# A change to a kernel

A Trainium2 kernel in raw Bass. Each change is traced through the code before it is run; then its result is given, and at the end why.

## The inputs

The reference program's inputs, by name, type and shape:

~~~text
x: float32 [1250, 1024]
src: int32 [20000]
dst: int32 [20000]
edge_weight: float32 [20000]
L0_gnn_wenc: float32 [500, 1024]
L0_gnn_benc: float32 [500]
L0_gnn_wdec: float32 [1024, 500]
L0_gnn_bdec: float32 [1024]
L0_gnn_conv_weight: float32 [500, 500]
L0_gnn_lin_weight: float32 [500, 500]
L0_ffn_rhs: float32 [1024, 1024]
L1_gnn_W1: float32 [1024, 512]
L1_gnn_b1: float32 [512]
L1_gnn_Wg: float32 [4, 1024, 1]
L1_gnn_bg: float32 [4, 1]
L1_ffn_W_r: float32 [1024, 1024]
L1_ffn_W_k: float32 [1024, 1024]
L1_ffn_W_v: float32 [1024, 1024]
L1_ffn_mu_r: float32 [1024]
L1_ffn_mu_k: float32 [1024]
~~~

## The kernel

This version passes the check below. Parts that the changes do not touch are left out, as marked.

~~~python
from contextlib import ExitStack
import concourse.bass as bass
from concourse import mybir
F32 = mybir.dt.float32
BF16 = mybir.dt.bfloat16
F32R = mybir.dt.float32r
I32 = mybir.dt.int32
I16 = mybir.dt.int16
ALU = mybir.AluOpType
ACT = mybir.ActivationFunctionType
AX = mybir.AxisListType
N, D, E = 1250, 1024, 20000
TN = 125
NT = N // TN
CH = E // TN
EMB = 500
MB = EMB // TN
KD = D // 128
H = 512
STEPS = 4
W = 22
NWIN = -(-N // W)
PADN = 1275
HALF = 512
MAGIC = float(3 << 22)
EPS = 1e-5
COLS = [(0, 418), (418, 416), (834, 416)]
RING = 5
PARTS = 3 * NT
SLOTS = 4
DENSE = 3 * MB * KD + NT * MB
EARLY = 4
LN_AT = {t: 4 + 4 * (t - EARLY) for t in range(EARLY, NT)}
UNROLLED = 28
STAGED = 5
GROUPS = [(0, 4), (4, 4), (8, 2)]
HALVES = 2
HT = NT // HALVES
HN = HT * TN
BLOCKS = 3 * KD
HP = HN + 1
HGROUPS = [(0, 314), (314, 312)]
REAL = [(0, 314), (314, 311)]
OPERAND = [0, 1, 1, 0]
MIX_AT = {5: (0, 1, 2, 3), 6: (4, 5, 6), 7: (7,)}
STORES = [(0, 4), (4, 6), (6, 8)]
ARENA = 52360
SPLIT = 35744
def group_end(n):
    return KD * min(n + 1, 12) + MB * max(n + 1 - 12, 0)
def tiles_for(n):
    return -(-n // TN)
def build(nc, x, src, dst, edge_w, wenc_t, benc, wdec_t, bdec, conv, lin_t, rhs, W1, b1, Wg, bg,
          W_ffn, mu_r, mu_k, out):
    with ExitStack() as ctx:
        def sem(name):
            return ctx.enter_context(nc.semaphore(name))
        def sb(name, shape, dt=F32):
            return ctx.enter_context(nc.sbuf_tensor(name, shape, dt))
# ... lines 60 to 62 left out
        def own(name, off, shape, dt=F32R):
            return nc.alloc_sbuf_tensor_at(name, shape, dt, offset=arena_base + 4 * off)
        def aligned(off):
            return -(-off // 8) * 8
        def at(off, n, rows=TN):
            if off + n <= SPLIT:
                return arena_low[0:rows, off:off + n]
            return arena_high[0:rows, off - SPLIT:off - SPLIT + n]
        def tiles(off, a, b, rows=TN):
            return at(off, a * b, rows).rearrange("p (a b) -> p a b", b=b)
        edges = tiles(0, 2 * NT, PADN)
        counts = edges[:, NT:2 * NT, :]
        X = tiles(0, NT, D)
        o_tail = NT * D
        assert PADN >= N + W
        raw2 = [at(o_tail + b * D, D, 128) for b in range(2)]
        xT = tiles(o_tail, KD, TN, 128)
        o_a = aligned(2 * NT * PADN)
        xlnT = tiles(o_a, KD, N, 128)
        h2 = tiles(o_a, NT, EMB)
        qT = at(o_a, NT * KD * TN // 2, 128).bitcast(BF16).rearrange("p (t k n) -> p t k n", t=NT, k=KD)
        counts16 = at(NT * PADN, NT * N // 2).bitcast(I16).rearrange("p (s n) -> p s n", n=N)
        x_staged = tiles(NT * PADN + NT * N // 2, STAGED, D)
        assert NT * PADN + NT * N // 2 + STAGED * D <= o_a
        g_lo = own("g_lo", NT * PADN + NT * N // 2, [128, NT, H])
        g_hi = own("g_hi", o_a, [128, NT, H])
        o_b = aligned(o_a + NT * H)
        houtT = tiles(o_b, MB, N)
        state = own("state", o_b, [128, NT, H], F32)[0:TN]
        o_c = aligned(o_b + NT * H)
        assert o_c == SPLIT
        wenc = tiles(o_c, KD, EMB, 128)
        wdec = tiles(o_c, MB, D)
        w1 = tiles(o_c, KD, H, 128)
        m_scratch = own("m_scratch", o_c, [128, RING, 4 * TN], F32)
        o_hi = aligned(o_c + RING * 4 * TN)
        o_lo = aligned(o_hi + RING * 4 * TN)
        m_hi = own("m_hi", o_hi, [128, RING, 4 * TN])
        m_lo = own("m_lo", o_lo, [128, RING, 4 * TN])
        diag = tiles(o_lo + RING * 4 * TN, NT, TN)
        o_d = o_c + KD * H
        hT = tiles(o_d, MB, N)
        qR = at(o_d, KD * D // 2, 128).bitcast(BF16).rearrange("p (k n) -> p k n", k=KD)
        o_e = aligned(o_d + NT * H)
        xin = [at(o_e + b * D, D) for b in range(2)]
        y = [at(o_e + (2 + b) * D, D) for b in range(2)]
        convw = tiles(o_e, MB, EMB)
        linw = tiles(o_e + 2 * D, MB, EMB)
        raw1 = [at(o_e + b * D, D, 128) for b in range(2)]
        qtile = [at(o_e + b * D // 2, D // 2).bitcast(BF16) for b in range(2)]
        b1_row = at(o_e, H)
        tmp = [at(o_e + D + b * H, H) for b in range(2)]
        o_f = aligned(o_e + 4 * D)
        bdec_row = at(o_f, D)
        rs_row = at(o_f + D, D, 128)
        inv_row = at(o_f + 2 * D, D, 128)
        wg_row = [at(o_f + b * D, D) for b in range(2)]
        deg_sum_rows = at(o_f + 2 * D, N)
        first_counts = at(o_f + 2 * D, N // 2).bitcast(I16)
        def columns(i, k=1):
            return at(o_f + i * CH, k * CH)
        e_int = columns(0, 2).bitcast(I32).rearrange("p (a c) -> p a c", a=2)
        e_f = columns(2, 2).rearrange("p (a c) -> p a c", a=2)
        e_w = columns(4)
        w_part = columns(5, 3).rearrange("p (a c) -> p a c", a=3)
        src_lo, s0, s1, s2, key0, key = (columns(8 + i) for i in range(6))
        base_i = columns(14).bitcast(I32)
        extremes = at(o_d, 2 * CH).rearrange("p (a c) -> p a c", a=2)
        reduced = at(o_d + 2 * CH, 2 * CH).rearrange("p (a c) -> p a c", a=2)
        as_bf16 = at(o_d + 4 * CH, CH // 2).bitcast(BF16)
        hot_words = 252 + NT * W // 2
        o_hot = [o_e + 3 * D, o_e + 3 * D + hot_words, o_f + 15 * CH, o_f + 15 * CH + hot_words]
        assert len(o_hot) == SLOTS and 2 * hot_words <= D and o_hot[3] + hot_words <= ARENA
        lo_hot = [at(o, 252).bitcast(BF16).rearrange("p (a s) -> p a s", a=4) for o in o_hot]
        win_hot = [at(o + 252, NT * W // 2).bitcast(BF16) for o in o_hot]
        w_raw = [own(f"w_raw{b}", o_tail + b * D, [128, D], F32) for b in range(2)]
        o_xop = [aligned(o_tail + 2 * D), o_a]
        x_hi = [own(f"x_hi{b}", o_xop[b], [128, KD, HP]) for b in range(2)]
        x_lo = [own(f"x_lo{b}", aligned(o_xop[b] + KD * HP), [128, KD, HP]) for b in range(2)]
        o_mixed = aligned(o_xop[0] + 2 * KD * HP)
        mixed = [at(o_mixed + b * HP, HP, 128) for b in range(2)]
        o_w = [aligned(NT * PADN + NT * N // 2 + NT * H), aligned(o_f + 2 * D + 2 * HN - D)]
        w_hi = [own(f"w_hi{b}", aligned(o_e + 2 * D) + b * D, [128, D]) for b in range(2)]
        w_lo = [own(f"w_lo{b}", o_w[b], [128, D]) for b in range(2)]
        xl = tiles(o_c, KD, HN + 1, 128)
        gates = tiles(o_c + KD * (HN + 1), KD, HN, 128)
        o_mixt = o_c + KD * (2 * HN + 1)
        mixt = [at(o_mixt + b * HN, HN, 128) for b in range(2)]
        yl = [at(o_f + b * D, D) for b in range(2)]
        turn_banks = [(6, 7), (0, 1)]
        def place(c):
            return c % 2 if c < HT else 0
        prod = [at(o_f + D + b * HN, HN, 128) for b in range(2)]
        assert o_mixed + 2 * HP <= o_w[0] and o_w[0] + D <= o_a
        assert o_xop[1] + 2 * KD * HP <= SPLIT and o_mixt + 2 * HN <= o_e + 2 * D
        assert aligned(o_e + 2 * D) + 2 * D <= o_f and o_w[1] + D <= ARENA
        ident = sb("ident", [128, 128])
        identb = sb("identb", [128, 128], BF16)
        ones = sb("ones", [128, 128])
        iota = sb("iota", [128, NT * W], BF16)
        win_start = sb("win_start", [128, NWIN])
        st = sb("st", [128, 12])
        mv = sb("mv", [128, 2])
        std = sb("std", [128, 1])
        rstd = sb("rstd", [128, 1])
        eps = sb("eps", [128, 1])
        flag = sb("flag", [128, 4])
        npass_i = sb("npass_i", [128, 1], I32)
        benc_c = sb("benc_c", [128, MB])
        deg_c = sb("deg_c", [128, NT])
        dis_c = sb("dis_c", [128, NT])
        amax = sb("amax", [128, 1])
        lscale = sb("lscale", [128, NT])
        linv = sb("linv", [128, NT])
        magic = sb("magic", [128, 2])
        dot_a = sb("dot_a", [128, NT])
        dot_b = sb("dot_b", [128, NT])
        bias_b = sb("bias_b", [128, STEPS * NT])
        bg_row = sb("bg_row", [128, STEPS])
        mu = sb("mu", [128, 4, KD])
        ps = ctx.enter_context(nc.psum_tensor("ps", [128, 8, HALF], F32))
        def bank(i, n=HALF, rows=TN, o=0):
            return ps[0:rows, i, o:o + n]
        def tile_of(a, t):
            return a[:, bass.ds(t, 1), :].rearrange("p a d -> p (a d)")
        ld_edges, ld_enc, ld_conv, ld_lin, ld_dec = (sem("ld_edges"), sem("ld_enc"), sem("ld_conv"),
                                                       sem("ld_lin"), sem("ld_dec"))
# ... lines 190 to 213 left out
        bias_set, diag_set, a_row, tanh_out = sem("bias_set"), sem("diag_set"), sem("a_row"), sem("tanh_out")
        m_set, hi_set, lo_set, g_hi_set, g_lo_set = (sem("m_set"), sem("hi_set"), sem("lo_set"), sem("g_hi_set"),
                                                     sem("g_lo_set"))
        slot_free, g_mm, g_out, x3_ready = sem("slot_free"), sem("g_mm"), sem("g_out"), sem("x3_ready")
        mu_set, part_mix, mix_set, x_hi_set, x_lo_set = (sem("mu_set"), sem("part_mix"), sem("mix_set"),
                                                         sem("x_hi_set"), sem("x_lo_set"))
        half_turned, half_copied, col_set = sem("half_turned"), sem("half_copied"), sem("col_set")
        zero_col = sem("zero_col")
        w_hi_set, w_lo_set, block_mm = sem("w_hi_set"), sem("w_lo_set"), sem("block_mm")
# ... lines 223 to 230 left out
        NG = 12 + NT + 12
        NM = STEPS * PARTS
# ... lines 233 to 283 left out
            def load_weights(half, first):
                with sp.Fori(first, BLOCKS - 1, 2) as i:
                    for b in range(2):
                        sp.wait_ge(w_lo_set, half * BLOCKS + i + b - 1)
                        sp.dma_start(w_raw[b][:], W_ffn[bass.ds(i + b, 1)].rearrange("a p m -> p (a m)")
                                     ).then_inc(ld_block[b], 16)
            def store(half, d0, d1):
                sp.wait_ge(y_out, 2 * (half * KD + d1))
                nodes, columns = slice(half * HT, (half + 1) * HT), slice(d0 * 128, d1 * 128)
                sp.dma_start(out_t[:, nodes, columns], X[:, nodes, columns]).then_inc(stored, 16)
# ... lines 294 to 300 left out
        def _(pool):
# ... lines 302 to 353 left out
            def low_part(k, p):
                m = slice(0, part_list[p][2] * TN)
                pool.wait_ge(hi_set, k * PARTS + p + 1)
                pool.tensor_tensor(m_lo[0:TN, p % RING, m], m_scratch[0:TN, p % RING, m],
                                   m_hi[0:TN, p % RING, m].bitcast(F32), ALU.subtract).then_inc(lo_set, 1)
            def low_weights(i, b):
                pool.wait_ge(w_hi_set, i + 1)
                pool.tensor_tensor(w_lo[b][:], w_raw[b][:], w_hi[b][:].bitcast(F32), ALU.subtract).then_inc(w_lo_set, 1)
            def add_state(t):
                pool.wait_ge(g_out, (STEPS - 1) * NT + t + 1)
                pool.tensor_tensor(X[:, t, H:D], X[:, t, H:D], state[:, t, :], ALU.add).then_inc(x3_ready, 1)
            with pool.Fori(0, STEPS - 1) as k:
# ... lines 366 to 379 left out
        def _(dve):
            def variance(xt, n):
                dve.bn_stats(st[0:TN, 0:6], xt[:, 0:HALF]).then_inc(ln_step, 1)
                dve.bn_stats(st[0:TN, 6:12], xt[:, HALF:D]).then_inc(ln_step, 1)
                dve.wait_ge(ln_step, n * 3 + 2)
                dve.bn_aggr(mv[0:TN, :], st[0:TN, :]).then_inc(ln_var, 1)
            def inverse_deviation(n):
                dve.wait_ge(ln_std, n + 1)
                dve.reciprocal(rstd[0:TN, :], std[0:TN, :]).then_inc(ln_step, 1)
                dve.wait_ge(ln_step, n * 3 + 3)
            def stats(xt, n):
                variance(xt, n)
                inverse_deviation(n)
            def normalise(dst_ap, xt):
                dve.tensor_scalar(dst_ap, xt, mv[0:TN, 0:1], rstd[0:TN, :],
                                  ALU.subtract, ALU.mult).then_inc(ln_out, 1)
            dve.wait_ge(consts, 10)
            count = [0]
            def then(ins):
                count[0] += 1
                ins.then_inc(prep, 1)
                dve.wait_ge(prep, count[0])
# ... lines 402 to 436 left out
            def hots(c, b):
                dve.tensor_scalar(lo_hot[b][:, 3, 0:TN], iota[0:TN, 0:TN], src_lo[:, bass.ds(c, 1)], None,
                                  ALU.is_equal).then_inc(plain_ready, 1)
                dve.tensor_scalar(win_hot[b], iota[0:TN, :], key[:, bass.ds(c, 1)], None,
                                  ALU.is_equal).then_inc(hot_ready, 1)
            start_regs = [dve.alloc_register(f"start{b}") for b in range(SLOTS)]
            def windows_of(c, n):
                dve.reg_load(start_regs[0:n], base_i[0:1, bass.ds(c, n)])
                return [dve.snap(r, min_val=0, max_val=N - 1) for r in start_regs[0:n]]
            def add_chunk(start, b, i, first=False):
                dve.wait_ge(chunk_sum, i + 1)
                if not first:
                    dve.wait_ge(chunk_added, i)
                window = edges[:, :, bass.ds(start, W)]
                dve.tensor_tensor(window, bank(4 + b, 2 * NT * W).rearrange("p (a w) -> p a w", w=W),
                                  window, ALU.add).then_inc(chunk_added, 1)
            def set_window(j):
                in_pass = [0]
                def step(ins):
                    in_pass[0] += 1
                    ins.then_inc(window_set, 1)
                    dve.wait_ge(window_set, j * 9 + in_pass[0])
# ... lines 459 to 468 left out
            def first_chunks(j):
                for c in range(SLOTS):
                    hots(c, c)
                add_chunk(windows_of(0, 1)[0], 0, j * CH, first=True)
            def other_chunks(j, c0):
                with dve.Fori(c0, CH - SLOTS + 1, SLOTS) as c:
                    starts = windows_of(c - SLOTS + 1, SLOTS)
                    for b in range(SLOTS):
                        hots(c + b, b)
                        add_chunk(starts[b], (b + 1) % SLOTS, j * CH + c + b - SLOTS + 1)
                starts = windows_of(CH - SLOTS + 1, SLOTS - 1)
                for c in range(CH - SLOTS + 1, CH):
                    add_chunk(starts[c - (CH - SLOTS + 1)], c % SLOTS, j * CH + c)
                dve.wait_ge(chunk_added, j * CH + CH)
# ... lines 483 to 513 left out
            dve.wait_ge(deg_sum, 1)
            dve.tensor_scalar(deg_c[0:TN, :], bank(4, NT), 1.0, None, ALU.max).then_inc(deg_col, 1)
            dve.wait_ge(deg_root, 1)
            dve.reciprocal(dis_c[0:TN, :], deg_c[0:TN, :]).then_inc(dis_set, 1)
# ... lines 518 to 528 left out
            for t in range(NT):
                xt = X[:, t, :]
                dve.wait_ge(xb_ready, t + 1)
                for h in range(2):
                    dve.wait_ge(dec_mm, 2 * t + h + 1)
                    col = slice(h * HALF, (h + 1) * HALF)
                    xb = x_staged[:, t, col] if t < STAGED else xt[:, col]
                    dve.tensor_tensor(xt[:, col], bank(2 * (t % 2) + h), xb, ALU.add).then_inc(dec_out, 1)
                dve.wait_ge(dec_out, 2 * t + 2)
# ... lines 538 to 549 left out
            def dot_products(gt, k, t):
                for i, (dot, junk) in enumerate(((dot_a, tmp[0]), (dot_b, tmp[1]))):
                    dve.tensor_tensor_reduce(junk, gt, wg_row[k % 2][:, i * H:(i + 1) * H], 1.0, 0.0,
                                             ALU.mult, ALU.add, dot[0:TN, t:t + 1]).then_inc(dots, 1)
# ... lines 554 to 572 left out
            def graph_input(t):
                if t == 0:
                    dve.wait_ge(ld_wg[0], 16)
                    dve.wait_ge(ld_b1, 16)
                dve.wait_ge(g0_mm, t + 1)
                dve.tensor_tensor(state[:, t, :], bank(4), b1_row, ALU.add).then_inc(g0_out, 1)
                dve.wait_ge(g0_out, t + 1)
                dve.wait_ge(x2_ready, 2 * min(t + 3, NT))
                dve.wait_ge(dots, 2 * t)
                dot_products(state[:, t, :], 0, t)
# ... lines 583 to 589 left out
            def bias_and_diag(k, t0, cnt):
                dve.wait_ge(dots, 2 * (NT * k + t0 + cnt))
                dve.tensor_scalar(bias_b[0:TN, k * NT + t0:k * NT + t0 + cnt], dot_b[0:TN, t0:t0 + cnt], bg_row[0:TN, k:k + 1], None,
                                  ALU.add).then_inc(bias_set, 1)
                for t in range(t0, t0 + cnt):
                    dve.tensor_scalar(diag[:, t, :], ident[0:TN, 0:TN], dot_a[0:TN, t:t + 1], None,
                                      ALU.mult).then_inc(diag_set, 1)
            def matrix_part(k, p):
                g, t0, cnt, s = part_list[p]
                dve.wait_ge(tanh_out, k * PARTS + p + 1)
                m = m_scratch[0:TN, p % RING, 0:cnt * TN]
                dve.tensor_tensor(m, m, counts16[:, s, t0 * TN:(t0 + cnt) * TN], ALU.mult).then_inc(m_set, 1)
            def low_state(k, t):
                dve.wait_ge(g_hi_set, k * NT + t + 1)
                dve.scalar_tensor_tensor(g_lo[0:TN, t, :], state[:, t, :], dis_c[0:TN, t:t + 1],
                                         g_hi[0:TN, t, :].bitcast(F32), ALU.mult, ALU.subtract).then_inc(g_lo_set, 1)
            def new_state(k, g):
                t0, cnt = GROUPS[g]
                if k == 0 and g == 0:
                    dve.wait_ge(g0_added, NT)
                for t in range(t0, t0 + cnt):
                    if t < t0 + cnt - 1:
                        dve.wait_ge(g_mm, k * (NT - len(GROUPS)) + t - g + 1)
                    else:
                        dve.wait_ge(slot_free, k * PARTS + (g + 1) * NT)
                    dve.scalar_tensor_tensor(state[:, t, :], bank(t % 5), dis_c[0:TN, t:t + 1], state[:, t, :],
                                             ALU.mult, ALU.add).then_inc(g_out, 1)
            def next_inputs(k, g):
                t0, cnt = GROUPS[g]
                if k + 1 < STEPS:
                    dve.wait_ge(ld_wg[(k + 1) % 2], 16 * ((k + 1) // 2 + 1))
                    for t in range(t0, t0 + cnt):
                        dve.wait_ge(g_out, k * NT + t + 1)
                        dve.wait_ge(dots, 2 * ((k + 1) * NT + t))
                        dot_products(state[:, t, :], k + 1, t)
                    bias_and_diag(k + 1, t0, cnt)
            dve.wait_ge(ld_small, 48)
            for t0, cnt in GROUPS:
                bias_and_diag(0, t0, cnt)
            for k in range(STEPS):
                for p in range(PARTS):
                    if p < NT:
                        low_state(k, p)
                    matrix_part(k, p)
                    if p == RING - 1 and k:
                        new_state(k - 1, 2)
                        next_inputs(k - 1, 2)
                    if p == NT + RING - 1:
                        new_state(k, 0)
                        next_inputs(k, 0)
                    if p == 2 * NT + RING - 1:
                        new_state(k, 1)
                next_inputs(k, 1)
            dve.tensor_scalar(mu[:, 2:4, :], mu[:, 0:2, :], -1.0, 1.0, ALU.mult, ALU.add).then_inc(mu_set, 1)
            def last_norm(c):
                dve.wait_ge(x3_ready, c + 1)
                stats(X[:, c, :], c + 3 * NT)
                before = c - 1 if c < HT else c
                if before > 0:
                    dve.wait_ge(half_turned, 2 * before)
                normalise(yl[place(c)], X[:, c, :])
            def mix(m):
                which, k = m // KD % 2, m % KD
                dve.wait_ge(part_mix, m + 1)
                if m >= 2:
                    dve.wait_ge(x_lo_set, m - 1)
                dve.scalar_tensor_tensor(mixed[m % 2][:, 0:HN], xl[:, k, 1:HN + 1], mu[:, which, k:k + 1], mixt[m % 2],
                                         ALU.mult, ALU.add).then_inc(mix_set, 1)
            def low_mix(m):
                k, b = m % KD, OPERAND[m // KD]
                dve.wait_ge(x_hi_set, m + 1)
                dve.tensor_tensor(x_lo[b][:, k, :], mixed[m % 2], x_hi[b][:, k, :].bitcast(F32),
                                  ALU.subtract).then_inc(x_lo_set, 1)
            def low_act(j):
                d, (c0, cn), b = j // 2 % KD, HGROUPS[j % 2], j // (2 * KD)
                dve.wait_ge(act_hi_set, j + 1)
                dve.tensor_tensor(x_lo[b][:, d, c0:c0 + cn], mixed[j % 2][:, 0:cn],
                                  x_hi[b][:, d, c0:c0 + cn].bitcast(F32), ALU.subtract).then_inc(act_lo_set, 1)
            def add_back(n):
                half, d = divmod(n, KD)
                dve.wait_ge(turned_back, n + 1)
                col = slice(d * 128, (d + 1) * 128)
                for t0, cnt, b in ((0, 4, 4), (4, HT - 4, 5)):
                    xt = X[:, half * HT + t0:half * HT + t0 + cnt, col]
                    dve.tensor_tensor(xt, xt, bank(b, cnt * 128).rearrange("p (t f) -> p t f", t=cnt),
                                      ALU.add).then_inc(y_out, 1)
            for c in range(HT):
                last_norm(c)
                if c == 0:
                    new_state(STEPS - 1, 2)
            dve.wait_ge(slot_free, NM)
            dve.wait_ge(lo_set, NM)
            dve.memset(xl[:, :, 0:1], 0.0).then_inc(col_set, 1)
            for b in range(2):
                dve.memset(mixed[b][:, HN:HP], 0.0).then_inc(zero_col, 1)
            for m in range(KD):
                mix(m)
                if m:
                    low_mix(m - 1)
            low_mix(KD - 1)
            for half in range(HALVES):
                base = half * BLOCKS
                for d in range(KD):
                    m = (2 * half + 1) * KD + d
                    mix(m)
                    low_mix(m)
                    if half and d == 0:
                        add_back(KD - 1)
                first = half * 2 * KD
                for j in range(first, first + 2 * KD):
                    dve.wait_ge(relu_set, j + 1)
                    relu = mixed[j % 2][:, 0:HGROUPS[j % 2][1]]
                    dve.tensor_tensor(relu, relu, relu, ALU.mult).then_inc(act_set, 1)
                    if j > first:
                        low_act(j - 1)
                low_act(first + 2 * KD - 1)
                for d in range(KD):
                    n = half * KD + d
                    if half == 0 and d < HT:
                        last_norm(HT + d)
                    if half == 0:
                        for k in MIX_AT.get(d, ()):
# ... lines 712 to 727 left out
        def _(act):
            def root(n):
                act.wait_ge(ln_var, n + 1)
                act.activation(std[0:TN, :], mv[0:TN, 1:2], ACT.Sqrt, bias=eps[0:TN, :]).then_inc(ln_std, 1)
            act.wait_ge(consts, 10)
            def turned_copy(t, half, b):
                act.wait_ge(turned, 2 * t + half + 1)
                act.activation(xlnT[:, 4 * half:4 * half + 4, t * TN:(t + 1) * TN],
                               bank(b, 4 * TN, 128).rearrange("p (k n) -> p k n", k=4),
                               ACT.Copy).then_inc(turned_out, 1)
            for t in range(EARLY):
                root(t)
                for half in range(2):
                    turned_copy(t, half, 2 * (t % 2) + half)
            def weigh(c, b, i):
                act.wait_ge(plain_ready, i + 1)
                for p in range(2):
                    last = act.activation(lo_hot[b][:, p, 0:TN], lo_hot[b][:, 3, 0:TN], ACT.Copy,
                                          scale=w_part[:, p, bass.ds(c, 1)])
                last.then_inc(part01_ready, 1)
            def group_out(n):
                act.wait_ge(mm, n + 1)
                if n < 12:
                    c0, cn = COLS[n // MB]
                    m = n % MB
                    act.activation(hT[:, m, c0:c0 + cn], bank(n % 3, cn), ACT.Sigmoid,
                                   bias=benc_c[0:TN, m:m + 1]).then_inc(mm_out, 1)
                else:
                    act.activation(h2[:, n - 12, :], bank(n % 3, EMB), ACT.Copy).then_inc(mm_out, 1)
            act.wait_ge(ld_enc, 32)
            n = 0
            for c in range(CH):
                weigh(c, c % SLOTS, c)
                for t, at_chunk in LN_AT.items():
                    if c == at_chunk:
                        root(t)
                    for half in range(2):
                        if c == at_chunk + 3 + half:
                            turned_copy(t, half, 3)
                while n < 12 + NT and group_end(n) * CH <= (c - 2) * DENSE:
                    group_out(n)
                    n += 1
# ... lines 770 to 791 left out
            def round_tile(t):
                b = t % 2
                act.wait_ge(q_step, 3 * t + 3)
                act.activation(y[b], y[b], ACT.Identity, bias=magic[0:TN, 0:1],
                               scale=linv[0:TN, t:t + 1]).then_inc(q_rounded, 1)
                act.wait_ge(q_rounded, 2 * t + 1)
                if t >= 2:
                    act.wait_ge(q_turned, t - 1)
                act.activation(qtile[b], y[b], ACT.Identity, bias=magic[0:TN, 1:2]).then_inc(q_rounded, 1)
            def round_rhs(k):
                act.wait_ge(rmul, k + 1)
                act.activation(raw2[k % 2], raw2[k % 2], ACT.Identity, bias=magic[:, 0:1]).then_inc(rround, 1)
                act.wait_ge(rround, k + 1)
                act.activation(qR[:, k, :], raw2[k % 2], ACT.Identity, bias=magic[:, 1:2]).then_inc(rq, 1)
            def q_copy(t):
                act.wait_ge(q_turned, t + 1)
                turned_q = ps[:, 4, :].bitcast(BF16)[:, 0:KD * 126].rearrange("p (k n) -> p k n", k=KD)
                act.activation(qT[:, t, :, :], turned_q[:, :, 0:TN], ACT.Copy).then_inc(q_copied, 1)
            root(NT)
            for t in range(NT):
                round_tile(t)
                if t + 1 < NT:
                    root(t + NT + 1)
                if t < KD:
                    round_rhs(t)
                q_copy(t)
            def x_copy(t, first=False):
                for half in range(2):
                    if not first:
                        act.wait_ge(g0_mm, t)
                    act.wait_ge(turned, 2 * NT + 2 * t + half + 1)
                    act.activation(xT[:, 4 * half:4 * half + 4, :],
                                   bank(2 + half, 4 * TN, 128).rearrange("p (k n) -> p k n", k=4),
                                   ACT.Copy).then_inc(turned_out, 1)
            act.wait_ge(rq, KD)
            root(2 * NT)
            root(2 * NT + 1)
            x_copy(0, first=True)
            with act.Fori(1, NT - 1) as t:
                root(t + 2 * NT + 1)
                x_copy(t)
            x_copy(NT - 1)
            def high_weights(i):
                if i >= 2:
                    act.wait_ge(block_mm, 2 * (i - 1))
                act.wait_ge(ld_block[i % 2], 16 * (i // 2 + 1))
                act.activation(w_hi[i % 2][:], w_raw[i % 2][:], ACT.Copy).then_inc(w_hi_set, 1)
            def high_part(k, p, first):
                m = slice(0, part_list[p][2] * TN)
                if p >= RING or not first:
                    act.wait_ge(slot_free, k * PARTS + p - RING + 1)
                act.wait_ge(m_set, k * PARTS + p + 1)
                act.activation(m_hi[0:TN, p % RING, m], m_scratch[0:TN, p % RING, m], ACT.Copy).then_inc(hi_set, 1)
            def step(k, first):
                for p, (g, t0, cnt, s) in enumerate(part_list):
                    if g == 0:
                        if not first:
                            act.wait_ge(g_out, k * NT + s - NT + 1)
                            act.wait_ge(slot_free, k * PARTS + s - NT + 1)
                        act.activation(g_hi[0:TN, s, :], state[:, s, :], ACT.Copy,
                                       scale=dis_c[0:TN, s:s + 1]).then_inc(g_hi_set, 1)
                        for i, (first_source, _) in enumerate(GROUPS):
                            if s == first_source:
                                act.wait_ge(bias_set, k * len(GROUPS) + i + 1)
                    if s == 0:
                        act.wait_ge(a_row, k * len(GROUPS) + g + 1)
                    if p >= RING or not first:
                        act.wait_ge(lo_set, k * PARTS + p - RING + 1)
                    act.activation(m_scratch[0:TN, p % RING, 0:cnt * TN], bank(5 + g, cnt * TN), ACT.Tanh,
                                   bias=bias_b[0:TN, k * NT + s:k * NT + s + 1]).then_inc(tanh_out, 1)
                    if p:
                        high_part(k, p - 1, first)
                high_part(k, PARTS - 1, first)
            act.wait_ge(g0_out, NT)
            for k in range(STEPS):
                step(k, k == 0)
                if k == 0:
                    for b in range(2):
                        high_weights(b)
            def half_copy(c):
                j = c % HT
                for i in range(2):
                    act.wait_ge(half_turned, 2 * c + i + 1)
                    act.activation(xl[:, 4 * i:4 * i + 4, 1 + j * TN:1 + (j + 1) * TN],
                                   bank(turn_banks[place(c)][i], 4 * TN, 128).rearrange("p (k n) -> p k n", k=4),
                                   ACT.Copy).then_inc(half_copied, 1)
            def mix_term(m):
                which, k = m // KD % 2, m % KD
                if m >= 2:
                    act.wait_ge(mix_set, m - 1)
                act.activation(mixt[m % 2], xl[:, k, 0:HN], ACT.Copy,
                               scale=mu[:, 2 + which, k:k + 1]).then_inc(part_mix, 1)
            def high_mix(m):
                k, b = m % KD, OPERAND[m // KD]
                act.wait_ge(mix_set, m + 1)
                act.activation(x_hi[b][:, k, :], mixed[m % 2], ACT.Copy).then_inc(x_hi_set, 1)
            root(3 * NT)
            act.wait_ge(slot_free, NM)
            act.wait_ge(lo_set, NM)
            for c in range(HT):
                if c + 1 < HT:
                    root(3 * NT + c + 1)
                half_copy(c)
            act.wait_ge(mu_set, 1)
            act.wait_ge(zero_col, 2)
            act.wait_ge(col_set, 1)
            act.wait_ge(half_copied, 2 * HT)
            for m in range(KD):
                mix_term(m)
                if m:
                    high_mix(m - 1)
            high_mix(KD - 1)
            for half in range(HALVES):
                base = half * BLOCKS
                for d in range(KD):
                    if base + d:
                        high_weights(base + d + 1)
                    mix_term((2 * half + 1) * KD + d)
                    if d == 0:
                        if half == 0:
                            act.wait_ge(x3_ready, NT)
                        else:
                            act.wait_ge(block_mm, 2 * BLOCKS)
                    high_mix((2 * half + 1) * KD + d)
                    for g, (c0, cn) in enumerate(REAL):
                        act.wait_ge(block_mm, 2 * (base + d) + g + 1)
                        act.activation(gates[:, d, c0:c0 + cn], bank(2 * (d % 2) + g, cn, 128),
                                       ACT.Sigmoid).then_inc(gate_set, 1)
                first = half * 2 * KD
                def high_act(j):
                    d, (c0, cn) = j // 2 % KD, HGROUPS[j % 2]
                    act.wait_ge(act_set, j + 1)
                    act.activation(x_hi[half][:, d, c0:c0 + cn], mixed[j % 2][:, 0:cn],
                                   ACT.Copy).then_inc(act_hi_set, 1)
                for j in range(first, first + 2 * KD):
# ... lines 927 to 929 left out
                    if j < first + 2:
                        act.wait_ge(x_lo_set, (2 * half + 2) * KD)
                    else:
                        act.wait_ge(act_lo_set, j - 1)
                    cn = HGROUPS[j % 2][1]
# ... lines 935 to 938 left out
                for d in range(KD):
                    if half == 0 and d < HT:
                        root(3 * NT + HT + d)
                    if base + 2 * KD + d + 1 < HALVES * BLOCKS:
                        high_weights(base + 2 * KD + d + 1)
                    if half == 0:
                        if d == 0:
                            act.wait_ge(mix_set, 2 * KD)
                            act.activation(xl[:, :, 0], xl[:, :, HN], ACT.Copy).then_inc(col_set, 1)
                            act.wait_ge(col_set, 2)
                        if d < HT:
                            half_copy(HT + d)
                        for k in MIX_AT.get(d, ()):
                            if k == 0:
                                act.wait_ge(half_copied, 4 * HT)
                            mix_term(2 * KD + k)
                            high_mix(2 * KD + k)
        @block.tensor
        def _(pe):
            def turn(tile, banks, done):
                for half in range(2):
                    for k in range(4):
                        f = 4 * half + k
                        t = pe.transpose(bank(banks[half], TN, 128, k * TN), tile[:, f * 128:(f + 1) * 128],
                                         ident[0:TN, 0:TN])
                    t.then_inc(done, 1)
            pe.wait_ge(consts, 10)
            for t in range(EARLY):
                b = t % 2
                pe.wait_ge(ln_out, t + 1)
                if t >= 2:
                    pe.wait_ge(turned_out, 2 * t - 2)
                turn(y[b], (2 * b, 2 * b + 1), turned)
            def turn_beside(t, half):
                pe.wait_ge(ln_out, t + 1)
                pe.wait_ge(turned_out, 2 * t + half)
                for k in range(4):
                    f = 4 * half + k
                    last = pe.transpose(bank(3, TN, 128, k * TN), y[0][:, f * 128:(f + 1) * 128], ident[0:TN, 0:TN])
                last.then_inc(turned, 1)
            def chunk_product(b, i):
                pe.wait_ge(part01_ready, i + 1)
                pe.wait_ge(part2_ready, i + 1)
                pe.wait_ge(hot_ready, i + 1)
                for p in range(3):
                    pe.matmul(bank(4 + b, NT * W), lo_hot[b][:, p, 0:TN], win_hot[b],
                              start=(p == 0), stop=(p == 2), skip_group_check=True)
                pe.matmul(bank(4 + b, NT * W, TN, NT * W), lo_hot[b][:, 3, 0:TN], win_hot[b],
                          start=False, stop=True, skip_group_check=True).then_inc(chunk_sum, 1)
            def dense_product(i):
                if i < 12 * KD:
# ... lines 990 to 1032 left out
            def degrees():
                pe.wait_ge(deg_rows, NT - 1)
                for t in range(NT):
                    last = pe.matmul(bank(4, 1, TN, t), deg_sum_rows[:, t * TN:(t + 1) * TN], ones[0:TN, 0:1],
                                     start=True, stop=True, skip_group_check=True)
                last.then_inc(deg_sum, 1)
# ... lines 1039 to 1041 left out
            for m in range(MB):
                for i, (c0, cn) in enumerate(COLS):
                    pe.wait_ge(mm_out, n - 3)
                    for s in range(NT):
                        pe.matmul(bank(n % 4, cn), h2[:, s, m * TN:(m + 1) * TN],
                                  edges[:, s, c0:c0 + cn], start=(s == 0), stop=False)
                    if n == 12 + NT:
                        pe.wait_ge(ld_lin, 16)
                    for k in range(MB):
                        last = pe.matmul(bank(n % 4, cn), linw[:, k, m * TN:(m + 1) * TN], hT[:, k, c0:c0 + cn],
                                         start=False, stop=(k == MB - 1))
                    last.then_inc(mm, 1)
                    n += 1
                    if (m, i) == (1, 0):
                        degrees()
            def turn_q(t):
                pe.wait_ge(q_rounded, 2 * t + 2)
                if t:
                    pe.wait_ge(q_copied, t)
                for f in range(KD):
                    last = pe.transpose(ps[:, 4, :].bitcast(BF16)[:, f * 126:f * 126 + TN],
                                        qtile[t % 2][:, f * 128:(f + 1) * 128], identb[0:TN, 0:TN])
                last.then_inc(q_turned, 1)
# ... lines 1065 to 1076 left out
            def integer_product(t):
                pe.wait_ge(q_copied, t + 1)
                pe.wait_ge(int_scaled, 2 * t)
                for h in range(2):
                    for k in range(KD):
                        lhs = qT[:, bass.ds(t, 1), k, :].rearrange("p t n -> p (t n)")
                        last = pe.matmul(bank(h), lhs, qR[:, k, h * HALF:(h + 1) * HALF],
                                         start=(k == 0), stop=(k == KD - 1))
                    last.then_inc(int_mm, 1)
            def graph_input(t, first=False):
                pe.wait_ge(turned_out, 2 * NT + 2 * t + 2)
                if not first:
                    pe.wait_ge(g0_out, t)
                for k in range(KD):
                    last = pe.matmul(bank(4), xT[:, k, :], w1[:, k, :], start=(k == 0), stop=(k == KD - 1))
                last.then_inc(g0_mm, 1)
            def turn_x(t):
                pe.wait_ge(ln_out, 2 * NT + t + 1)
                pe.wait_ge(turned_out, 2 * NT + 2 * t)
                turn(y[1], (2, 3), turned)
            pe.wait_ge(rq, KD)
            pe.wait_ge(dec_out, 2 * (NT - 1))
            integer_product(0)
            turn_q(NT - 1)
            pe.wait_ge(dec_out, 2 * NT)
            integer_product(1)
            turn_x(0)
            pe.wait_ge(ld_w1, 16)
            integer_product(2)
            graph_input(0, first=True)
            turn_x(1)
            with pe.Fori(3, NT) as t:
                integer_product(t)
                graph_input(t - 2)
                turn_x(t - 1)
            graph_input(NT - 2)
            turn_x(NT - 1)
            graph_input(NT - 1)
            def target_row(k, g, first):
                t0, cnt = GROUPS[g]
                pe.wait_ge(diag_set, k * NT + t0 + cnt)
                if not first:
                    pe.wait_ge(tanh_out, (k - 1) * PARTS + (g + 1) * NT)
                for d in range(cnt):
                    last = pe.matmul(bank(5 + g, TN, TN, d * TN), ones[0:TN, 0:TN], diag[:, t0 + d, :],
                                     start=True, stop=True, skip_group_check=True)
                last.then_inc(a_row, 1)
            def group_sums(k, g, first):
                t0, cnt = GROUPS[g]
                for s in range(NT):
                    slot = (g * NT + s) % RING
                    pe.wait_ge(lo_set, k * PARTS + g * NT + s + 1)
                    if g == 0:
                        pe.wait_ge(g_lo_set, k * NT + s + 1)
                    for d in range(cnt):
                        t = t0 + d
                        if s == 0 and (t >= 5 or not first):
                            pe.wait_ge(g_out, k * NT + t - 4)
                        m = slice(d * TN, (d + 1) * TN)
                        for i, (lhs, rhs_s) in enumerate(((m_hi, g_hi), (m_hi, g_lo), (m_lo, g_hi))):
                            last = pe.matmul(bank(t % 5), lhs[0:TN, slot, m], rhs_s[0:TN, s, :],
                                             start=(s == 0 and i == 0), stop=(s == NT - 1 and i == 2))
                        if s == NT - 1 and d < cnt - 1:
                            last.then_inc(g_mm, 1)
                    last.then_inc(slot_free, 1)
            pe.wait_ge(g0_out, NT)
            for g in range(len(GROUPS)):
                target_row(0, g, True)
            group_sums(0, 0, True)
            group_sums(0, 1, True)
            with pe.Fori(1, STEPS) as k:
                target_row(k, 0, False)
                group_sums(k - 1, 2, False)
                target_row(k, 1, False)
                group_sums(k, 0, False)
                target_row(k, 2, False)
                group_sums(k, 1, False)
            group_sums(STEPS - 1, 2, False)
            def turn_half(c):
                pe.wait_ge(ln_out, c + 3 * NT + 1)
                before = c - 1 if c < HT else c
                if before > 0:
                    pe.wait_ge(half_copied, 2 * before)
                turn(yl[place(c)], turn_banks[place(c)], half_turned)
            def block(i, b, operand, bank_free, ready):
                pe.wait_ge(w_lo_set, i + 1)
                for g, (c0, cn) in enumerate(HGROUPS):
                    pe.wait_ge(*bank_free(g))
                    for k in range(KD):
                        if ready:
                            pe.wait_ge(*ready(k, g))
                        w = slice(k * 128, (k + 1) * 128)
                        for j, (lhs, rhs_s) in enumerate(((w_hi, x_hi), (w_hi, x_lo), (w_lo, x_hi))):
                            last = pe.matmul(bank(2 * b + g, cn, 128), lhs[b][:, w],
                                             rhs_s[operand][:, k, c0:c0 + cn],
                                             start=(k == 0 and j == 0), stop=(k == KD - 1 and j == 2))
                    last.then_inc(block_mm, 1)
            def blocks(base, operand, out, count, before, ready, between=None):
                for d in range(2):
                    block(base + d, d, operand, lambda g: before(d, g), ready if d == 0 else None)
                    if d == 0 and between is not None:
                        turn_back(between)
                with pe.Fori(2, KD - 1, 2) as d:
                    for b in range(2):
                        block(base + d + b, b, operand, lambda g: (out, count + 2 * (d + b - 2) + g + 1), None)
            def turn_back(n):
                pe.wait_ge(prod_set, 2 * n + 2)
                if n:
                    pe.wait_ge(y_out, 2 * n)
                for t in range(HT):
                    last = pe.transpose(bank(4 + t // 4, 128, TN, (t % 4) * 128),
                                        prod[n % 2][:, t * TN:(t + 1) * TN], ident[:, :])
                last.then_inc(turned_back, 1)
            pe.wait_ge(tanh_out, NM)
            pe.wait_ge(g_out, STEPS * NT - 2)
            for c in range(HT):
                turn_half(c)
            for half in range(HALVES):
                base, count = half * BLOCKS, half * 2 * KD
                def banks_before(d, g):
                    if half == 0:
                        return g_out, STEPS * NT
                    return prod_set, count - 3 + 2 * d + g
                blocks(base, half, gate_set, count, banks_before,
                       lambda k, g: (x_lo_set, half * 2 * KD + k + 1), KD - 1 if half else None)
                blocks(base + KD, 1 - half, relu_set, count, lambda d, g: (gate_set, count + 2 * (KD - 2 + d) + g + 1),
                       lambda k, g: (x_lo_set, (half * 2 + 1) * KD + k + 1))
                for d in range(KD):
                    def value_banks(g):
                        if d < 2:
                            return relu_set, count + 2 * (KD - 2 + d) + g + 1
                        return prod_set, count + 2 * (d - 2) + g + 1
                    block(base + 2 * KD + d, d % 2, half, value_banks,
                          (lambda k, g: (act_lo_set, count + 2 * k + g + 1)) if d == 0 else None)
                    if d:
                        turn_back(half * KD + d - 1)
                    if half == 0 and d < HT:
                        turn_half(HT + d)
            turn_back(HALVES * KD - 1)
def kernel(x, src, dst, edge_weight, L0_gnn_wenc, L0_gnn_benc, L0_gnn_wdec, L0_gnn_bdec, L0_gnn_conv_weight,
# ... lines 1217 to 1221 left out
    def chunks(a):
        return np.asarray(a).reshape(CH, TN).T
    def blocks(a, p):
        return np.asarray(a).reshape(-1, p).T
    def output_blocks(w):
        return np.asarray(w).reshape(KD, 128, KD, 128).transpose(0, 3, 2, 1).reshape(KD, 128, D)
    arrays = {
        "x": x, "src": chunks(src), "dst": chunks(dst), "edge_w": chunks(edge_weight),
        "wenc_t": np.asarray(L0_gnn_wenc).T, "benc": blocks(L0_gnn_benc, TN),
        "wdec_t": np.asarray(L0_gnn_wdec).T, "bdec": L0_gnn_bdec,
        "conv": L0_gnn_conv_weight, "lin_t": np.asarray(L0_gnn_lin_weight).T, "rhs": L0_ffn_rhs,
        "W1": L1_gnn_W1, "b1": L1_gnn_b1, "Wg": np.asarray(L1_gnn_Wg).reshape(STEPS, 2 * H),
        "bg": np.asarray(L1_gnn_bg).reshape(STEPS),
        "W_ffn": np.concatenate([output_blocks(w) for w in (L1_ffn_W_r, L1_ffn_W_k, L1_ffn_W_v)]),
        "mu_r": blocks(L1_ffn_mu_r, 128), "mu_k": blocks(L1_ffn_mu_k, 128),
    }
    arrays = {k: np.ascontiguousarray(v) for k, v in arrays.items()}
    nc = bacc.Bacc("TRN2", target_bir_lowering=False, num_devices=1)
    args = {k: nc.dram_tensor(f"in_{k}", v.shape, mybir.dt.from_np(v.dtype), kind="ExternalInput").ap()
            for k, v in arrays.items()}
    args["out"] = nc.dram_tensor("out_x", (N, D), F32, kind="ExternalOutput").ap()
    build(nc, **args)
    got = run_bass_kernel_spmd(nc, [{f"in_{k}": v for k, v in arrays.items()}], core_ids=[0])
    return got.results[0]["out_x"]
~~~

## The check

Each version is built for the chip and then run in the instruction-level simulator with its race detector on. The run must end, and the outputs must be finite and agree with the reference within bounds. A version can fail by a data race, a semaphore race, a deadlock, NaN or inf, wrong values, a read of memory that it has not written, or a refusal by the build. The simulator fills memory that was never written with NaN and refuses most reads of bytes that still belong to an earlier tile.

## Change 1, to the kernel above

~~~diff
--- before.py
+++ after.py
@@ -148,10 +148,13 @@
         gates = tiles(o_c + KD * (HN + 1), KD, HN, 128)
         o_mixt = o_c + KD * (2 * HN + 1)
         mixt = [at(o_mixt + b * HN, HN, 128) for b in range(2)]
-        yl = [at(o_f + b * D, D) for b in range(2)]
-        turn_banks = [(6, 7), (0, 1)]
+        yl = [at(o_f, D), at(o_f + D, D)] + [at(NT * PADN + i * D, D) for i in range(HT - 2)]
+        turn_banks = [(6, 7), (0, 1), (2, 5)]
+        assert (HT - 2) * D <= NT * N // 2
         def place(c):
-            return c % 2 if c < HT else 0
+            return c if c < HT else 0
+        def banks_of(c):
+            return turn_banks[place(c) % 3]
         prod = [at(o_f + D + b * HN, HN, 128) for b in range(2)]
         assert o_mixed + 2 * HP <= o_w[0] and o_w[0] + D <= o_a
         assert o_xop[1] + 2 * KD * HP <= SPLIT and o_mixt + 2 * HN <= o_e + 2 * D
@@ -631,22 +634,22 @@
                     if p < NT:
                         low_state(k, p)
                     matrix_part(k, p)
-                    if p == RING - 1 and k:
+                    if p == 1 and k:
+                        next_inputs(k - 1, 1)
                         new_state(k - 1, 2)
+                    if p == 6 and k:
                         next_inputs(k - 1, 2)
                     if p == NT + RING - 1:
                         new_state(k, 0)
                         next_inputs(k, 0)
                     if p == 2 * NT + RING - 1:
                         new_state(k, 1)
-                next_inputs(k, 1)
             dve.tensor_scalar(mu[:, 2:4, :], mu[:, 0:2, :], -1.0, 1.0, ALU.mult, ALU.add).then_inc(mu_set, 1)
             def last_norm(c):
                 dve.wait_ge(x3_ready, c + 1)
                 stats(X[:, c, :], c + 3 * NT)
-                before = c - 1 if c < HT else c
-                if before > 0:
-                    dve.wait_ge(half_turned, 2 * before)
+                if c >= HT:
+                    dve.wait_ge(half_turned, 2 * c)
                 normalise(yl[place(c)], X[:, c, :])
             def mix(m):
                 which, k = m // KD % 2, m % KD
@@ -673,10 +676,10 @@
                     xt = X[:, half * HT + t0:half * HT + t0 + cnt, col]
                     dve.tensor_tensor(xt, xt, bank(b, cnt * 128).rearrange("p (t f) -> p t f", t=cnt),
                                       ALU.add).then_inc(y_out, 1)
+            dve.wait_ge(m_set, NM)
             for c in range(HT):
                 last_norm(c)
-                if c == 0:
-                    new_state(STEPS - 1, 2)
+            new_state(STEPS - 1, 2)
             dve.wait_ge(slot_free, NM)
             dve.wait_ge(lo_set, NM)
             dve.memset(xl[:, :, 0:1], 0.0).then_inc(col_set, 1)
@@ -873,7 +876,7 @@
                 for i in range(2):
                     act.wait_ge(half_turned, 2 * c + i + 1)
                     act.activation(xl[:, 4 * i:4 * i + 4, 1 + j * TN:1 + (j + 1) * TN],
-                                   bank(turn_banks[place(c)][i], 4 * TN, 128).rearrange("p (k n) -> p k n", k=4),
+                                   bank(banks_of(c)[i], 4 * TN, 128).rearrange("p (k n) -> p k n", k=4),
                                    ACT.Copy).then_inc(half_copied, 1)
             def mix_term(m):
                 which, k = m // KD % 2, m % KD
@@ -885,12 +888,11 @@
                 k, b = m % KD, OPERAND[m // KD]
                 act.wait_ge(mix_set, m + 1)
                 act.activation(x_hi[b][:, k, :], mixed[m % 2], ACT.Copy).then_inc(x_hi_set, 1)
-            root(3 * NT)
+            for c in range(HT):
+                root(3 * NT + c)
             act.wait_ge(slot_free, NM)
             act.wait_ge(lo_set, NM)
             for c in range(HT):
-                if c + 1 < HT:
-                    root(3 * NT + c + 1)
                 half_copy(c)
             act.wait_ge(mu_set, 1)
             act.wait_ge(zero_col, 2)
@@ -1121,10 +1123,12 @@
                     last = pe.matmul(bank(5 + g, TN, TN, d * TN), ones[0:TN, 0:TN], diag[:, t0 + d, :],
                                      start=True, stop=True, skip_group_check=True)
                 last.then_inc(a_row, 1)
-            def group_sums(k, g, first):
+            def group_sums(k, g, first, row_beside=None):
                 t0, cnt = GROUPS[g]
                 for s in range(NT):
                     slot = (g * NT + s) % RING
+                    if s == NT // 2 and row_beside is not None:
+                        target_row(k, row_beside, first)
                     pe.wait_ge(lo_set, k * PARTS + g * NT + s + 1)
                     if g == 0:
                         pe.wait_ge(g_lo_set, k * NT + s + 1)
@@ -1147,17 +1151,15 @@
             with pe.Fori(1, STEPS) as k:
                 target_row(k, 0, False)
                 group_sums(k - 1, 2, False)
-                target_row(k, 1, False)
-                group_sums(k, 0, False)
+                group_sums(k, 0, False, row_beside=1)
                 target_row(k, 2, False)
                 group_sums(k, 1, False)
             group_sums(STEPS - 1, 2, False)
             def turn_half(c):
                 pe.wait_ge(ln_out, c + 3 * NT + 1)
-                before = c - 1 if c < HT else c
-                if before > 0:
-                    pe.wait_ge(half_copied, 2 * before)
-                turn(yl[place(c)], turn_banks[place(c)], half_turned)
+                if c >= 3:
+                    pe.wait_ge(half_copied, 2 * (c - 2 if c < HT else c))
+                turn(yl[place(c)], banks_of(c), half_turned)
             def block(i, b, operand, bank_free, ready):
                 pe.wait_ge(w_lo_set, i + 1)
                 for g, (c0, cn) in enumerate(HGROUPS):
~~~

### Trace

1. The diff, hunk by hunk.
   - Layout: `yl` grows to five rows. `yl[0]`, `yl[1]` stay at `o_f`, `o_f + D`; `yl[2..4]` go to `NT * PADN + i * D`. `turn_banks` gains `(2, 5)`; `place(c)` is c below 5, else 0; `banks_of` is added.
   - Step loop (DVE): `next_inputs(k-1, 1)` and `new_state(k-1, 2)` run at p == 1, `next_inputs(k-1, 2)` at p == 6; the tail `next_inputs(k, 1)` goes.
   - `last_norm`: the `half_turned` wait stays only for c >= HT.
   - Last phase (DVE): `dve.wait_ge(m_set, NM)` is added; `new_state(STEPS-1, 2)` follows five norms.
   - `half_copy`: bank names. ACT: five `root` calls precede the copies.
   - PE: `target_row(k, 1)` moves inside `group_sums(k, 0)` at s == 5. `turn_half` waits `half_copied` from c = 3.

2. Is every step's input still made, once, in order? For k = 1, 2, 3 DVE runs `next_inputs(k-1,1)` at p = 1. The `dots` waits there are 2*(10k+4) to 2*(10k+7); group 0 was added at p = 14 of k-1, giving 20k+8 = 2*(10k+4). Group 2 follows from 20k+16. The removed tail call for k = 3 did nothing because `k + 1 < STEPS` is false. `bias_set` still climbs by group, 3k+1, 3k+2, 3k+3.

3. Can DVE block at p = 1? It first needs `tanh_out` 30k+1 and 30k+2. ACT needs `bias_set` 3k+1 and `a_row` 3k+1; the latter comes from `target_row(k,0)`, which needs `diag_set` 10k+4, made at p = 14 of k-1. Then `new_state(k-1,2)` needs `slot_free` 30k, hence `group_sums(k-1,2)` with `lo_set` up to 30k. ACT's `high_part(k-1,29)` stands at the end of `step(k-1)` and needs `m_set` 30k, made before DVE step k. Its accumulator banks 3 and 4 need `g_out` at most 10(k-1)+5, made at p = 24. No wait leads back to the blocked DVE.

4. Does ACT stall before DVE reaches p = 6? ACT at s = 4 waits `bias_set` 3k+2, issued by DVE after part 1. ACT at s = 8 waits `g_out` 10k-1, also from p = 1, and `bias_set` 3k+3. DVE at p = 6 needs only tanh number 6, which ACT issues before s = 8. ACT's `high_part(k,7)` comes after tanh 8, so it asks nothing of DVE before `next_inputs(k-1,2)`. This holds for k = 1 and k = 3 alike.

5. PE's moved row. At s = 5 of `group_sums(k,0)`, `target_row(k,1)` waits `diag_set` 10k+8 (DVE p = 1) and `tanh_out` 30(k-1)+20. To get there PE needs `lo_set` 30k+5; the s = 0 bank waits reach `g_out` 10k-1 at t = 3. ACT asks for `a_row` 3k+2 only at p = 10, and before it needs at most `slot_free` 30k+4 (`high_part(k,8)`) and `lo_set` 30k+6 (tanh 10). Does the latter come before the row? The order in ACT is `a_row` wait first, then the lo wait, and parts 0 to 4 suffice for PE to reach s = 5. `target_row(k,2)` needs `diag_set` 10k+10 from p = 6 and `lo_set` 30k+10; `high_part(k,9)` is issued after tanh 10, which by then has its row. The chain advances.

6. Does the row disturb open sums? `group_sums(k,0)` accumulates in banks 0 to 3; the row's `start=True` goes to bank 6. The Trainium skill's page on PSUM says such a start clears bits of one 2 KiB bank only. ACT may be reading bank 5 then, and has finished bank 6 of k-1 by the `tanh_out` wait. `diag` columns 4 to 7 were last read for `a_row` 3(k-1)+2, which precedes tanh results DVE has already waited for.

7. Other overwrites from the earlier `new_state(k-1,2)`: it writes `state` 8 and 9. ACT's reads for `g_hi` of k-1 precede `g_hi_set`, waited by `low_state`; ACT's next reads wait `g_out`. `g_lo` for step k is guarded through ACT's `slot_free` wait. SP's reload of `wg_row` is in omitted lines and is not guessed at; the dot count it could watch keeps its order.

8. The new rows in words. NT*PADN = 12750, so `yl[2..4]` cover 12750 to 15822. `counts16` covers 12750 to 19000: the reads in `matrix_part` end with `m_set`, and `dve.wait_ge(m_set, NM)` stands before the first norm. `g_lo` starts at 19000, clear. `w_raw` ends at 12288, clear. `x_hi[0]` starts at 12288 and runs 5008 words to 17296, so it does overlap all three rows. Can ACT write it early? `high_mix(0)` follows `act.wait_ge(half_copied, 2 * HT)`; each copy waits `half_turned`, incremented by PE after reading the row. Closed by data flow. `x_lo[0]` starts at 17296. Every view lies below SPLIT, and the DVE write and PE transpose have operands of the former kind.

9. Removed waits. For c = 0 to 4 each norm has its own row, so no `half_turned` wait is needed. `yl[0]`, `yl[1]` replace `wg_row`; their last reads were waited through `dots` in `bias_and_diag(3, 8, 2)`. At c = 5, `half_turned` 10 frees `yl[0]`.

10. Banks by hand. c = 0: 6, 7 after `tanh_out` NM. c = 1: 0, 1, and c = 2: 2, 5; `g_out` 38 means tiles 0, 1, 2, 5, 6, 7 were read, and tanh freed bank 5. c = 3 returns to 6, 7 with `half_copied` 2, both copies of c = 0. c = 4 returns to 0, 1 with `half_copied` 4. c = 5 waits 10. `new_state(3,2)` reads 3 and 4 only. The first `block` in bank 0 waits `x_lo_set` 1, which depends on all ten copies, before its first matmul. Banks 2 and 5 are then free too.

11. Deadlock in the tail? `last_norm(0..4)` needs `x3_ready` 5, from `add_state(4)` and `g_out` 35, made at p = 24. The Pool calls are in omitted lines; `add_state(8)` needs the later `g_out` 39, but tiles 0 to 4 do not. ACT does all five roots before waiting `slot_free` NM, which PE supplies without new DVE work. PE at c = 3 waits for ACT's copies, which follow those roots. `std`, `mv`, `rstd` are still stepped through `ln_var`, `ln_std`, `ln_step`.

12. Weighing: no fault was found. The riskiest new access is `yl[2..4]` laid over `counts16` and `x_hi[0]`; `dve.wait_ge(m_set, NM)` closes one side and `act.wait_ge(half_copied, 2 * HT)` the other. What remains open is the unseen Pool order and the SP waits. The version is expected to pass.

Verdict before the run: it passes the check (chance of passing: 90 in 100).

### Result

The version passed the check.

## Why change 1 passed

A near version deadlocked:

~~~text
DeadlockException: Deadlock detected!
simulate(): machine quiescent with 15 timeline(s) still parked — deadlock:
  Core 0: ACT waits for PE, PE waits for PL, PL waits for ACT.
  The program has branches, so an instruction said to be still to come may never run.
  Core 0: ACT is stuck at I-4239 (EventSemaphore, just before kernel.py:863): a_row (Sem171) is 4 and must be >= 5. PE I-7830 (Matmult, 
~~~

From that version to this one:

~~~diff
--- before.py
+++ after.py
@@ -1124,8 +1124,10 @@
                                      start=True, stop=True, skip_group_check=True)
                 last.then_inc(a_row, 1)
-            def group_sums(k, g, first):
+            def group_sums(k, g, first, row_beside=None):
                 t0, cnt = GROUPS[g]
                 for s in range(NT):
                     slot = (g * NT + s) % RING
+                    if s == NT // 2 and row_beside is not None:
+                        target_row(k, row_beside, first)
                     pe.wait_ge(lo_set, k * PARTS + g * NT + s + 1)
                     if g == 0:
@@ -1150,6 +1152,5 @@
                 target_row(k, 0, False)
                 group_sums(k - 1, 2, False)
-                group_sums(k, 0, False)
-                target_row(k, 1, False)
+                group_sums(k, 0, False, row_beside=1)
                 target_row(k, 2, False)
                 group_sums(k, 1, False)
~~~

The easiest place to break is the row for target group 1 in each later step. ACT needs it at part 10: with `k` = 1 it waits `a_row` 1*3+1+1 = 5. ACT issues `high_part(k, p - 1, first)` only after the tanh of part `p`, so part 9 is rounded after the tanh of part 10.

In the near version `target_row(k, 1, False)` followed the whole of `group_sums(k, 0, False)`. At s = 9 that call needs `lo_set` 40, the low half of part 9. `low_part` on Pool needs `hi_set` 40, which is ACT's `high_part(1, 9)`, queued behind the wait for `a_row` 5. The message shows that ring: ACT stuck with `a_row` 4 and needing 5, PE waiting for PL, PL for ACT. The semaphores of the last two links are likely `lo_set` and `hi_set`; the printed part does not name them.

In the passing version `if s == NT // 2 and row_beside is not None:` issues the row at s = 5, when PE has asked only for `lo_set` 35. ACT's waits ahead of the tanh of part 10, `slot_free` 34 and `lo_set` 36, need nothing beyond source 3 from PE and part 5 from Pool.

The rule comes from the code: a row must be issued before PE waits on a part that ACT rounds after using that row.

The trace in hindsight. The forecast was right. Step 5 decided it: it places the row after `lo_set` 30k+5, finds `slot_free` 30k+4 and `lo_set` 30k+6 ahead of ACT's part 10, and notes that `high_part(k,9)` comes after tanh 10, the fact on which the near version deadlocked. Step 12 ranks the rows laid over `counts16` and `x_hi[0]` as riskiest; that closes correctly, but the near run points to the row order. Steps 7 and 11 left the SP reload of `wg_row` and the Pool call order open, in omitted lines; the pass settles both for the simulator, while a chip was not run.

To carry over. When a producer call is moved into or past a loop of waits on an in-order engine, find the last wait on each semaphore ahead of it and check that its increment is not queued, directly or through another engine, behind the consumer of the moved call; a one-part lag such as `high_part(k, p - 1, first)` can decide it.
